# A change to a kernel

A Trainium2 kernel in raw Bass. Each change is traced through the code before it is run; then its result is given, and at the end why.

## The inputs

From the reference program:

~~~python
kernel_name = 'mk_adaln_ffn_d2_seqx_r8_c1b74d'
~~~

The reference program's inputs, by name, type and shape:

~~~text
x: float32 [16, 128, 128]
cond_256: float32 [16, 32]
L0_cond_Wqkv: float32 [384, 128]
L0_cond_bqkv: float32 [384]
L0_cond_Wout: float32 [128, 128]
L0_cond_bout: float32 [128]
L0_cond_Wc1: float32 [128, 160]
L0_cond_bc1: float32 [128]
L0_cond_Wc2: float32 [16, 128]
L0_cond_bc2: float32 [16]
L0_cond_We1: float32 [128, 32]
L0_cond_be1: float32 [128]
L0_cond_We2: float32 [128, 128]
L0_cond_be2: float32 [128]
L0_cond_ln_g: float32 [128]
L0_cond_ln_b: float32 [128]
L0_ffn_w_q: float32 [128, 2048]
L0_ffn_bn_gamma: float32 [2048]
L0_ffn_bn_beta: float32 [2048]
L0_ffn_keys: float32 [8, 32, 2, 128]
L0_ffn_down_embed: float32 [1024, 128]
L0_ffn_up_embed: float32 [1024, 128]
L1_cond_rms_w: float32 [128]
L1_cond_wg_W: float32 [128, 8]
L1_cond_wg_b: float32 [8]
L1_cond_gg_W: float32 [32, 8]
L1_cond_gg_b: float32 [8]
L1_cond_W1: float32 [8, 128, 256]
L1_cond_b1: float32 [8, 256]
L1_cond_W2: float32 [8, 256, 256]
L1_cond_b2: float32 [8, 256]
L1_cond_W3: float32 [8, 256, 128]
L1_cond_b3: float32 [8, 128]
L1_ffn_Wg: float32 [128, 8]
L1_ffn_W1: float32 [8, 128, 512]
L1_ffn_b1: float32 [8, 512]
L1_ffn_W2: float32 [8, 512, 128]
L1_ffn_b2: float32 [8, 128]
~~~

## The kernel

This version passes the check below. Parts that the changes do not touch are left out, as marked.

~~~python
from contextlib import ExitStack
import numpy as np
import concourse.bass as bass
from concourse import mybir
F32 = mybir.dt.float32
U32 = mybir.dt.uint32
ALU = mybir.AluOpType
ACT = mybir.ActivationFunctionType
AX_X = mybir.AxisListType.X
P = 128
B = 16
NH, HD = 16, 8
# ... lines 13 to 15 left out
PH = 8
NK = 32
NE = 8
# ... lines 19 to 22 left out
RING = 8
COLS_A = dict(wqT=128, wkT=128, wvT=128, bq=1, bk=1, head_of=16, woT=128, wo=128, wc1T=128, wc2T=16,
              we2T=128, peT=128, ident=128, bout=1, bc1=1, be1=1, gamma=16, beta=16, keysT=512)
# ... lines 26 to 44 left out
def program(nc, xtok, xT, pA, pL, pC, pR, p8, wq, wqT, down, up, w1, w2, w3, f1, f2, out):
# ... lines 46 to 51 left out
    with ExitStack() as ctx:
        def sb(name, shape, dt=F32):
            return ctx.enter_context(nc.sbuf_tensor(name, shape, dt))
        def sem(name):
            return ctx.enter_context(nc.semaphore(name))
        x_all = sb("x_all", [P, B, P])
        x1T_all = sb("x1T_all", [P, TOK])
        downT = sb("downT", [P, NK * NK])
        up_sb = sb("up_sb", [P, PH, P])
# ... lines 61 to 67 left out
        ident = sb("ident", [P, P])
# ... lines 69 to 76 left out
        region = sb("region", [P, 2 * RING, 1024])
        flat = region[:, :, :].rearrange("p a n -> p (a n)")
        used = [0]
        def part(n):
            used[0] += n
            assert used[0] <= 2 * RING * 1024
# ... lines 83 to 116 left out
        S = [region[:, n, :] for n in range(RING)]
        E = [region[:, RING + n, :] for n in range(RING)]
        x1s = [sb(f"x1s{a}", [P, P]) for a in range(2)]
        sim = [sb(f"sim{a}", [P, 16, NK]) for a in range(2)]
        top_keys = sb("top_keys", [P, 16, 8])
        pairs = sb("pairs", [P, PH, 8, 8])
        top = [sb(f"top{a}", [P, PH, 8]) for a in range(2)]
        neg_max = [sb(f"neg_max{a}", [P, PH]) for a in range(2)]
        dtop = sb("dtop", [P, PH, 8])
# ... lines 126 to 131 stand in the diff
        G = [G_both[:, 1024 * a:1024 * a + 1024] for a in range(2)]
        D = [W_both[:, 512 * r:512 * r + 512] for r in range(FG)]
        ET = [G_both[:, 512 * r:512 * r + 512] for r in range(FG)]
        o_c, T = W_both[:, :], G_both[:, :]
        PT = sb("PT", [P, 1024])
        x2s = [sb(f"x2s{a}", [P, P]) for a in range(2)]
# ... lines 138 to 156 left out
        pick = sb("pick", [P, 2, NE])
        cw = sb("cw", [P, 2, NE])
        cwT = sb("cwT", [NE, 2 * P])
        unused = sb("unused", [P, 1])
# ... lines 161 to 166 stand in the diff
        pe_setup, dve_setup, act_setup, pool_setup = (sem(n + "_setup") for n in ("pe", "dve", "act", "pool"))
        pe_norm, dve_norm, pool_norm, act_norm = (sem(n + "_norm") for n in ("pe", "dve", "pool", "act"))
        s_x = sem("s_x")
        s_qk, s_proj = sem("s_qk"), sem("s_proj")
# ... lines 171 to 174 left out
        s_S, s_mx, s_D, s_E, s_T, s_ET, s_pv = (sem("att_" + n) for n in ("S", "mx", "D", "E", "T", "ET", "pv"))
# ... lines 176 to 179 left out
        t_top, t_ez, t_zs, t_rz = (sem("t_" + n) for n in ("top", "ez", "zs", "rz"))
        t_Hp, t_G = sem("t_Hp"), sem("t_G")
        t_P, t_Tp, t_PT, t_x2p, t_x2, t_xst, t_ssq, t_trp, t_x2T = (
            sem("t_" + n) for n in ("P", "Tp", "PT", "x2p", "x2", "xst", "ssq", "trp", "x2T"))
        h_S, h_E, h_me, h_w = sem("h_S"), sem("h_E"), sem("h_me"), sem("h_w")
        e_h1, e_r1, e_h2, e_r2, e_hf, e_g = (sem("e_" + n) for n in ("h1", "r1", "h2", "r2", "hf", "g"))
        e_y, e_acc = sem("e_y"), sem("e_acc")
# ... lines 187 to 189 left out
        g_cw, g_cwTp, g_cwT, g_bias, g_badd, g_cTp, g_cT = (
            sem("g_" + n) for n in ("cw", "cwTp", "cwT", "bias", "badd", "cTp", "cT"))
        tables = sem("tables")
        g_out = sem("g_out")
        def wait(eng, s, value):
            if not isinstance(value, int) or value > 0:
                eng.wait_ge(s, value)
        def col(ap, i):
            return ap[:, ds(i, 1)] if not isinstance(i, int) else ap[:, i:i + 1]
        def cols(ap, i, n=P):
            return ap[:, ds(i * n, n)] if not isinstance(i, int) else ap[:, i * n:(i + 1) * n]
        def tile_of(ap, t):
            if isinstance(t, int):
                return ap[:, t, :]
            return ap[:, ds(t, 1), :].rearrange("p a n -> p (a n)")
        block = ctx.enter_context(nc.Block())
        @block.sync
        def _(sp):
# ... lines 208 to 213 left out
            sp.dma_start(ident[:, :], pA[:, A_AT["ident"][0]:A_AT["ident"][1]]).then_inc(ld_l, 16)
# ... lines 215 to 217 left out
            for dst, src in ((downT[:, :], down), (x_all[:, :, :], xtok.rearrange("b s e -> s b e")),
# ... lines 219 to 228 left out
            def store(Gn):
                sp.wait_ge(e_acc, 16 * Gn + 16)
# ... lines 231 to 237 left out
        def _(pool):
# ... lines 239 to 249 left out
            def values(b):
# ... lines 251 to 253 left out
                pool.tensor_tensor(heads(v_aug)[:, :, 0:HD], heads(v_stage), heads(R("bv")), ALU.add).then_inc(s_v, 1)
# ... lines 255 to 260 left out
            def head_keys(b):
                pool.wait_ge(s_q, b + 1)
                for r in range(FG):
                    wait(pool, s_S, FG * (b - 1) + r + 1)
                    pool.tensor_tensor(k_heads[:, 512 * r:512 * r + 512].rearrange("p (g n) -> p g n", g=FG),
                                       kT.unsqueeze(1).broadcast_to([P, FG, P]),
                                       A("head_of", FG * r, FG * r + FG).unsqueeze(2).broadcast_to([P, FG, P]),
                                       ALU.mult).then_inc(s_kh, 1)
            def stage_x1(t, a):
                wait(pool, t_Hp, 2 * t - 2)
                pool.tensor_copy(x1s[a][:, :], cols(x1T_all, t)).then_inc(t_x1s, 1)
# ... lines 272 to 279 left out
            def attend(b, more):
# ... lines 281 to 283 left out
                if more:
# ... lines 285 to 295 left out
            def pair_scores(t, a, h):
                hs = 8 * t + h
                if h == 0:
                    pool.wait_ge(t_simr, t + 1)
                wait(pool, h_me, hs - RING + 1)
                pool.tensor_tensor(
                    S[h].rearrange("p (i j) -> p i j", i=NK),
                    sim[a][:, h, :].unsqueeze(2).broadcast_to([P, NK, NK]),
# ... lines 304 to 311 stand in the diff
                pool.tensor_copy(tile_of(x_all, t), x2s[a][:, :]).then_inc(t_xst, 1)
            for c in range(4):
                pool.wait_ge(dve_norm, NORM_DVE.index(f"vareps{c}") + 1)
                pool.tensor_tensor(rstd[:, 4 * c:4 * c + 4], small[:, 4 * c:4 * c + 4], mhalf[:, 0:4],
                                   ALU.pow).then_inc(pool_norm, 1)
            def turn(g, peer, new, more=True):
                t = 2 * g
                if peer and new:
                    pair_scores(t, 0, 7)
                if new:
                    weigh(t - 1, 1)
                if more:
                    stage_x1(t + 2, 0)
                if new:
# ... lines 326 to 328 left out
                if not peer:
# ... lines 330 to 333 left out
                if more:
# ... lines 335 to 337 left out
                if more:
# ... lines 339 to 348 left out
            turn(NG - 1, True, True, more=False)
            turn(NG, False, True, more=False)
        @block.tensor
        def _(pe):
            def mm(o, l, r, start=True, stop=True):
                return pe.matmul(o, l, r, start=start, stop=stop)
# ... lines 355 to 357 left out
            mm(bank(7, 0, B), C("wc1c"), C("csT")).then_inc(pe_setup, 1)
            mm(bank(6, 0, B), C("we1T"), C("csT")).then_inc(pe_setup, 1)
            pe.wait_ge(dve_setup, DVE_SETUP.index("gate_rhs") + 1)
            mm(bank(5, 0, P), ones[0:CD, :], gate_rhs[0:CD, :]).then_inc(pe_setup, 1)
            pe.wait_ge(act_setup, 1)
            mm(banks[0:B, 1, 0:P], thT[:, 0:B], A("we2T")).then_inc(pe_setup, 1)
            def project(b):
                pe.wait_ge(s_x, b + 1)
                wait(pe, s_q, b)
                mm(bank(0, 0, P), A("wqT"), xTs)
                mm(bank(0, P, 2 * P), A("wkT"), xTs).then_inc(s_qk, 1)
                wait(pe, s_tanh, b)
                mm(bank(7, 0, P), xTs, A("wvT"))
                mm(bank(7, P, 2 * P), A("wc1T"), xTs).then_inc(s_proj, 1)
            def coherence(b):
                pe.wait_ge(s_tanh, b + 1)
                wait(pe, s_tl, b)
                mm(bank(1, 0, NH), thT, A("wc2T")).then_inc(s_coh, 1)
            def scores(b, r):
# ... lines 377 to 379 left out
                mm(bank(2 + r), qT, k_heads[:, 512 * r:512 * r + 512]).then_inc(s_S, 1)
            def transposes(b, r):
                pe.wait_ge(s_E, FG * b + r + 1)
                for g in range(FG):
                    m = pe.transpose(banks[:, 2 + r, P * g:P * g + P], D[r][:, P * g:P * g + P], A("ident"))
                m.then_inc(s_T, 1)
            def values(b, r):
                pe.wait_ge(s_ET, FG * b + r + 1)
                for g in range(FG):
                    h = FG * r + g
                    m = mm(bank(6, 9 * h, 9 * h + 9), ET[r][:, P * g:P * g + P], v_aug[:, 9 * h:9 * h + 9])
                m.then_inc(s_pv, 1)
            def out_T(b):
                pe.wait_ge(s_os, b + 1)
                pe.transpose(bank(6, 144, 272), o_s, A("ident")).then_inc(s_oTp, 1)
            def out_proj(b):
                pe.wait_ge(s_oT, b + 1)
                mm(bank(6, 144, 272), A("woT"), oT).then_inc(s_x1p, 1)
            def out_query(c, to):
                mm(bank(to), A("wo"), wq_sb[:, 512 * c:512 * c + 512]).then_inc(pe_setup, 1)
            def first_inputs(c):
# ... lines 401 to 407 left out
                mm(bank(c), x1s[0][:, :], downT[:, 512 * c:512 * c + 512]).then_inc(t_Hp, 1)
            def attend(b, more, project_more, first=False):
                transposes(b, 0)
                transposes(b, 1)
                if not more:
# ... lines 413 to 425 left out
                if more:
# ... lines 427 to 431 left out
                mm(bank(6, 384, 512), ones, v_aug.rearrange("p (h d) -> p h d", d=9)[:, :, 0:HD]).then_inc(s_vs, 1)
                for r in range(FG):
                    values(b, r)
                    if more and r < FG - 1:
# ... lines 436 to 438 left out
                if more:
# ... lines 440 to 445 left out
            pe.transpose(bank(1, 0, B), field_b[0:B, :], A("ident")[0:B, 0:B]).then_inc(pe_setup, 1)
# ... lines 447 to 449 left out
            mm(banks[0:B, 6, 0:P], fpT, A("peT")).then_inc(pe_setup, 1)
            out_query(1, 3)
            pe.wait_ge(dve_setup, DVE_SETUP.index("fa") + 1)
            pe.transpose(bank(1, 0, B), fa[0:B, :], A("ident")[0:B, 0:B]).then_inc(pe_setup, 1)
# ... lines 454 to 469 left out
            def cov_U(c):
                mm(bank(2 + c), cov, U[:, 512 * c:512 * c + 512]).then_inc(pe_norm, 1)
            def variance(c):
                wait_norm(f"T{c}")
                for k in range(4):
                    m = mm(bank(2 + c, k, k + 1), T[:, P * (4 * c + k):P * (4 * c + k + 1)], ones[:, 0:1])
                m.then_inc(pe_norm, 1)
            def folded_keys(c):
                wait_norm(f"ka{c}")
                for k in range(4 * c, 4 * c + 4):
                    m = mm(bank(2 + c // 2, NK * (k % 8), NK * (k % 8) + NK), wqT_sb[:, P * k:P * k + P],
# ... lines 481 to 484 left out
            mm(bank(7, 0, P), mean_bc, A("ident")).then_inc(pe_norm, 1)
            pe.wait_ge(s_x1, B)
            for t in range(B):
                if t % 4 == 0:
                    wait_norm(f"centred{t // 4}")
                m = mm(bank(6, 0, P), o_c[:, P * t:P * t + P], o_c[:, P * t:P * t + P],
# ... lines 491 to 500 left out
            mm(bank(7), ones, kb, start=True, stop=False)
# ... lines 502 to 507 left out
            mm(bank(7), x1neg, weff[:, :], start=False, stop=True).then_inc(pe_norm, 1)
            def key_scores(t, a):
                pe.wait_ge(t_x1s, t + 1)
                wait(pe, t_simr, t)
# ... lines 512 to 531 stand in the diff
                    m = mm(bank(6, 0, P), PT[:, P * c:P * c + P], up_sb[:, c, :], start=(c == 0), stop=(c == 7))
                m.then_inc(t_x2p, 1)
            def x2_T(t, a):
                pe.wait_ge(t_x2, t + 1)
                pe.transpose(bank(6, P, 2 * P), x2s[a][:, :], ident[:, :]).then_inc(t_trp, 1)
            def gate1(Gn):
                pe.wait_ge(t_x2T, 2 * Gn + 2)
                wait(pe, g_badd, 2 * Gn)
                for a in range(2):
                    m = mm(bank(7, 8 * a, 8 * a + 8), x2T[:, P * a:P * a + P], L("wgr"))
                m.then_inc(g_g1p, 1)
            def gate2(Gn):
                pe.wait_ge(g_cT, Gn + 1)
                for a in range(2):
                    m = mm(bank(7, 8 * a, 8 * a + 8), cT[:, P * a:P * a + P], L("wgf"))
                m.then_inc(g_g2p, 1)
            def weights_cwT(n):
                pe.wait_ge(g_cw, n + 1)
                for a in range(2):
                    m = pe.transpose(banks[0:NE, 7, P * a:P * a + P], cw[:, a, :], ident[:, :])
                m.then_inc(g_cwTp, 1)
            def weighted_bias(n, name):
                lo, hi = E_AT[name]
                pe.wait_ge(g_cwT, n + 1)
                for a in range(2):
                    m = mm(bank(7, 256 + P * a, 384 + P * a), cwT[:, P * a:P * a + P], epack[:, lo:hi])
                m.then_inc(g_bias, 1)
            def hidden1(Gn, e):
# ... lines 560 to 563 left out
                for n in range(2):
                    m = mm(bank(2, 256 * n, 256 * n + 256), w1_sb[:, e, P * n:P * n + P], x2T[:, :])
                m.then_inc(e_h1, 1)
            def hidden2(Gn, e):
                pe.wait_ge(e_r1, 8 * Gn + e + 1)
                wait(pe, e_r2, 8 * Gn + e)
                for n in range(2):
                    for k in range(2):
                        m = mm(bank(3, 256 * n, 256 * n + 256), w2_sb[:, e, k, P * n:P * n + P], H1[e % 2][:, k, :],
# ... lines 573 to 583 stand in the diff
                for b in range(2):
                    if e == 0:
                        pe.wait_ge((e_r1, e_r2)[b], 8 * Gn + 8)
                    else:
                        pe.wait_ge(e_g, 16 * Gn + 2 * e - 1 + b)
                    for f in range(2 * b, 2 * b + 2):
                        m = mm(bank(2 + b, 256 * (f % 2), 256 * (f % 2) + 256), f1_sb[:, e, P * f:P * f + P], cT[:, :])
                    m.then_inc(e_hf, 1)
            def sum_T(Gn):
                pe.wait_ge(e_acc, 16 * Gn + 8)
                for a in range(2):
                    m = pe.transpose(bank(7, P * a, P * a + P), acc[:, a, :], ident[:, :])
# ... lines 596 to 602 left out
            key_scores(0, 0)
            key_scores(1, 1)
            def turn(g, peer, new, old, more=True):
                t, G1, G2 = 2 * g, g - 1, g - 2
                for s in range(16):
                    if s < 4 and old:
# ... lines 609 to 614 stand in the diff
                        weights_cwT(2 * G2 + 1)
# ... lines 616 to 622 stand in the diff
                        key_scores(t + 2, 0)
                    if s == 4 and new:
                        gate1(G1)
                        hidden1(G1, 0)
                    if s == 4 and old:
                        outputs2(G2, 7)
                    if 4 <= s < 12 and new:
                        e = s - 4
                        if e < 7:
# ... lines 632 to 637 stand in the diff
                    if s == 8 and new:
                        weights_cwT(2 * G1)
# ... lines 640 to 647 stand in the diff
                            x2_T(t, 0)
                        if new:
                            outputs1(G1, 7)
                        if peer:
# ... lines 652 to 669 stand in the diff
            with pe.Fori(2, NG - 1) as g:
                turn(g, True, True, True)
            turn(NG - 1, True, True, True, more=False)
            turn(NG, False, True, True, more=False)
            turn(NG + 1, False, False, True, more=False)
        @block.scalar
        def _(act):
            act.wait_ge(pe_setup, 2)
            act.activation(thT[:, 0:B], bank(6, 0, B), ACT.Relu, bias=A("be1")).then_inc(act_setup, 1)
            def projected(b):
# ... lines 680 to 686 left out
                act.activation(v_stage, bank(7, 0, P), ACT.Copy).then_inc(s_vst, 1)
                wait(act, s_coh, b)
                act.activation(thT, bank(7, P, 2 * P), ACT.Tanh, bias=col(hidb, b)).then_inc(s_tanh, 1)
            def exps(b, r):
                act.wait_ge(s_D, FG * b + r + 1)
                act.activation(D[r], D[r], ACT.Exp, scale=float(HD) ** -0.5).then_inc(s_E, 1)
            def probs_T(b, r):
                act.wait_ge(s_T, FG * b + r + 1)
                wait(act, s_pv, FG * (b - 1) + r + 1)
                act.activation(ET[r], bank(2 + r), ACT.Copy).then_inc(s_ET, 1)
            def out_T(b):
                act.wait_ge(s_oTp, b + 1)
                wait(act, s_x1p, b)
                act.activation(oT, bank(6, 144, 272), ACT.Copy, accum_out=col(o_sum, b)).then_inc(s_oT, 1)
# ... lines 701 to 704 left out
            def out_query(c):
                act.wait_ge(pe_setup, PE_SETUP.index(f"U{c}") + 1)
                act.activation(U[:, 512 * c:512 * c + 512], bank((2, 3, 1, 0)[c]), ACT.Copy).then_inc(act_setup, 1)
            def attend(b, more, project_more, first=False):
# ... lines 709 to 721 left out
                act.activation(ec, tl, ACT.Exp, scale=-1.0).then_inc(s_ec, 1)
                if more:
# ... lines 724 to 731 left out
            act.activation(field_a[0:B, :], banks[0:B, 6, 0:P], ACT.Exp, bias=small[0:B, 10:11],
# ... lines 733 to 742 left out
            out_T(B - 1)
            out_x1(B - 1)
            def exp_pairs(t, a, h):
                hs = 8 * t + h
# ... lines 747 to 773 stand in the diff
            def squares(t, a):
                act.wait_ge(t_x2, t + 1)
                wait(act, t_ssq, t)
                act.activation(square[:, :], x2s[a][:, :], ACT.Square, accum_out=ssq[:, a:a + 1]).then_inc(t_ssq, 1)
            def x2_T(t, a, Gn):
                act.wait_ge(t_trp, t + 1)
                wait(act, e_h1, 8 * Gn)
                act.activation(x2T[:, P * a:P * a + P], bank(6, P, 2 * P), ACT.Copy).then_inc(t_x2T, 1)
# ... lines 782 to 788 left out
            def sum_T(Gn):
                act.wait_ge(g_cTp, Gn + 1)
                wait(act, e_hf, 16 * Gn)
                act.activation(cT[:, :], bank(7, 0, 256), ACT.Copy).then_inc(g_cT, 1)
# ... lines 793 to 795 left out
            def gate2_exp(Gn):
                act.wait_ge(g_g2p, Gn + 1)
                act.activation(lexp[:, :, :].rearrange("p a e -> p (a e)"), bank(7, 0, 16), ACT.Exp,
                               scale=-1.0).then_inc(g_exp2, 1)
# ... lines 800 to 806 left out
            def hidden_f(Gn, e):
                for b in range(2):
# ... lines 809 to 811 left out
                    for f in range(2 * b, 2 * b + 2):
                        m = act.activation(HF[e % 2][:, f, :], bank(2 + b, 256 * (f % 2), 256 * (f % 2) + 256),
                                           ACT.Gelu_apprx_tanh, bias=L("bf", 4 * e + f, 4 * e + f + 1))
                    m.then_inc(e_g, 1)
# ... lines 816 to 822 stand in the diff
            exp_top(0)
            for h in range(4):
                exp_pairs(0, 0, h)
            EXPS = {4: [5], 5: [6, 7], 6: [8], 7: [9, 10], 8: [11, 12], 9: [13], 10: [14, 15], 11: [16, 17],
                    12: [18, 19]}
            def turn(g, peer, new, old, more=True):
                t, G1, G2 = 2 * g, g - 1, g - 2
                for s in range(16):
# ... lines 831 to 837 stand in the diff
                    if s == 4 and peer:
                        exp_pairs(t, 0, 4)
                    if s == 4 and new:
                        hidden1(G1, 0)
                    if s == 4 and peer:
                        exp_top(t + 1)
                    if 4 <= s < 11 and new:
# ... lines 845 to 862 stand in the diff
                        squares(t, 0)
                    if s == 12 and new:
# ... lines 865 to 876 stand in the diff
                turn(g, True, True, True)
            turn(NG - 1, True, True, True, more=False)
            turn(NG, False, True, True, more=False)
            turn(NG + 1, False, False, True, more=False)
        @block.vector
        def _(v):
# ... lines 883 to 890 left out
            v.tensor_tensor(gate_rhs[0:CD, :].rearrange("p (b o) -> p b o", b=B), cs, gg, ALU.mult).then_inc(dve_setup, 1)
            v.wait_ge(pe_setup, 1)
            v.tensor_scalar(hidb, bank(7, 0, B), A("bc1"), None, ALU.add).then_inc(dve_setup, 1)
            v.tensor_tensor(gate_rows, R("wgb"), R("ggb"), ALU.add).then_inc(dve_setup, 1)
            setup_done("gate_rows")
            v.wait_ge(pe_setup, PE_SETUP.index("gate_bias") + 1)
            v.tensor_tensor(gate_bias[:, :, :], bank(5, 0, P).rearrange("p (b o) -> p b o", b=B),
                            gate_rows.unsqueeze(1).broadcast_to([P, B, NE]), ALU.add).then_inc(dve_setup, 1)
            v.wait_ge(pe_setup, PE_SETUP.index("field2") + 1)
            v.tensor_tensor(field_a[0:B, :], banks[0:B, 1, 0:P], R("be2", B), ALU.add).then_inc(dve_setup, 1)
# ... lines 901 to 905 left out
            v.tensor_scalar(small[0:B, 8:9], small[0:B, 7:8], 1e-5, None, ALU.add).then_inc(dve_setup, 1)
            v.wait_ge(pool_setup, 5)
            v.tensor_scalar(field_b[0:B, :], field_a[0:B, :], small[0:B, 6:7], small[0:B, 9:10],
                            ALU.subtract, ALU.mult).then_inc(dve_setup, 1)
            setup_done("f3")
            v.tensor_tensor(field_a[0:B, :], field_b[0:B, :], R("ln_g", B), ALU.mult).then_inc(dve_setup, 1)
            setup_done("f4g")
            v.tensor_tensor(field_b[0:B, :], field_a[0:B, :], R("ln_b", B), ALU.add).then_inc(dve_setup, 1)
# ... lines 914 to 916 left out
            v.tensor_reduce(small[0:B, 10:11], banks[0:B, 6, 0:P], AX_X, ALU.max, negate=True).then_inc(dve_setup, 1)
# ... lines 918 to 920 left out
            v.tensor_scalar(fa[0:B, :], field_a[0:B, :], small[0:B, 12:13], FIELD, ALU.mult, ALU.mult).then_inc(dve_setup, 1)
# ... lines 922 to 942 left out
            def attend(b, more):
                v.wait_ge(s_coh, b + 1)
                wait(v, s_ec, b)
                v.tensor_tensor(tl, bank(1, 0, NH), R("bc2"), ALU.add).then_inc(s_tl, 1)
                if more:
                    shifted_scores(b + 1)
                v.wait_ge(s_ec, b + 1)
                v.tensor_scalar(cden, ec, 1e-8 / (1 - FIELD), (1 + 1e-8) / (1 - FIELD), ALU.mult, ALU.add).then_inc(s_cden, 1)
# ... lines 951 to 953 left out
                v.tensor_tensor(zden.unsqueeze(2), o9[:, :, HD:HD + 1], cden.unsqueeze(2), ALU.mult).then_inc(s_zd, 1)
# ... lines 955 to 957 left out
                v.tensor_tensor(o_n.rearrange("p (h d) -> p h d", d=HD), o9[:, :, 0:HD],
                                rz_att.unsqueeze(2).broadcast_to([P, NH, HD]), ALU.mult).then_inc(s_on, 1)
# ... lines 960 to 963 left out
                v.scalar_tensor_tensor(o_s, bank(6, 384, 512), col(fas, b), o_n, ALU.mult, ALU.add).then_inc(s_os, 1)
# ... lines 965 to 974 left out
            v.tensor_reduce(small[:, 16:17], o_sum, AX_X, ALU.add).then_inc(dve_norm, 1)
            norm_done("mean_col")
            v.tensor_scalar(mean_bc, ones, small[:, 16:17], 1.0 / TOK, ALU.mult, ALU.mult).then_inc(dve_norm, 1)
# ... lines 978 to 984 left out
            v.tensor_reduce(small[:, 17:18], x1_sum, AX_X, ALU.add).then_inc(dve_norm, 1)
            norm_done("x1mean")
            v.tensor_scalar(x1neg, ones, small[:, 17:18], -1.0 / TOK, ALU.mult, ALU.mult).then_inc(dve_norm, 1)
            k3 = lambda ap: ap.rearrange("p (c k) -> p c k", k=NK)
            v.tensor_tensor(k3(kb), k3(A("keysT")), A("beta").unsqueeze(2).broadcast_to([P, 16, NK]), ALU.mult).then_inc(dve_norm, 1)
            v.wait_ge(ld_l, 48)
            v.tensor_scalar(L("wgr"), L("wgr"), L("rms"), None, ALU.mult).then_inc(dve_norm, 1)
            v.wait_ge(pe_norm, NORM_PE.index("cov") + 1)
            v.tensor_scalar(cov, bank(6, 0, P), 1.0 / TOK, None, ALU.mult).then_inc(dve_norm, 1)
            def products(c):
                v.wait_ge(pe_norm, NORM_PE.index(f"CU{c}") + 1)
                v.tensor_tensor(T[:, 512 * c:512 * c + 512], bank(2 + c), U[:, 512 * c:512 * c + 512],
                                ALU.mult).then_inc(dve_norm, 1)
            def variance(c):
                v.wait_ge(pe_norm, NORM_PE.index(f"var{c}") + 1)
                v.tensor_scalar(small[:, 4 * c:4 * c + 4], bank(2 + c, 0, 4), 1e-5, None, ALU.add).then_inc(dve_norm, 1)
            def scaled_keys(c):
                v.wait_ge(pool_norm, c + 1)
                v.tensor_tensor(scale_a[:, 4 * c:4 * c + 4], rstd[:, 4 * c:4 * c + 4], A("gamma", 4 * c, 4 * c + 4),
                                ALU.mult).then_inc(dve_norm, 1)
                norm_done(f"scale{c}")
                v.tensor_tensor(k3(ka[:, P * c:P * c + P]), k3(A("keysT", P * c, P * c + P)),
                                scale_a[:, 4 * c:4 * c + 4].unsqueeze(2).broadcast_to([P, 4, NK]), ALU.mult).then_inc(dve_norm, 1)
# ... lines 1008 to 1022 left out
            def key_sums(t, a):
                v.wait_ge(t_simp, t + 1)
                wait(v, h_S, 8 * t - 8)
                v.tensor_tensor(sim[a][:, :, :].rearrange("p c k -> p (c k)"), bank(6), sim_bias[:, :],
                                ALU.add).then_inc(topk, 1)
# ... lines 1028 to 1033 left out
            def pair_sums():
                v.wait_ge(topk, 2)
                v.tensor_tensor(pairs[:, :, :, :],
                                top_keys[:, 0:PH, :].unsqueeze(3).broadcast_to([P, PH, 8, 8]),
                                top_keys[:, PH:16, :].unsqueeze(2).broadcast_to([P, PH, 8, 8]), ALU.add).then_inc(topk, 1)
            def top_pairs(t, a):
                v.wait_ge(topk, 3)
                for h in range(PH):
                    m = v.max(top[a][:, h, :], pairs[:, h, :, :].rearrange("p a b -> p (a b)"))
# ... lines 1043 to 1046 left out
                v.tensor_scalar(neg_max[a][:, :].unsqueeze(2), top[a][:, :, 0:1], -1.0, None, ALU.mult).then_inc(t_sim, 1)
                wait(v, t_ez, t)
                v.tensor_tensor(dtop[:, :, :], top[a][:, :, :], top[a][:, :, 0:1].broadcast_to([P, PH, 8]),
                                ALU.subtract).then_inc(t_top, 1)
            def top_sums(t, a):
                v.wait_ge(t_ez, t + 1)
# ... lines 1053 to 1078 stand in the diff
                v.tensor_scalar(msq[:, :], ssq[:, :], 1.0 / P, 1e-6, ALU.mult, ALU.add).then_inc(g_msq, 1)
            def logits(Gn):
                v.wait_ge(g_rms, Gn + 1)
                v.wait_ge(g_g1p, Gn + 1)
                wait(v, g_exp1, Gn)
                for a in range(2):
                    m = v.scalar_tensor_tensor(lg[:, a, :], bank(7, 8 * a, 8 * a + 8), rms[:, a:a + 1],
                                               tile_of(gate_bias, 2 * Gn + a), ALU.mult, ALU.add)
# ... lines 1087 to 1094 left out
            def exp_sum(Gn):
                v.wait_ge(g_exp1, Gn + 1)
                v.tensor_reduce(lsum[:, :], lexp[:, :, :], AX_X, ALU.add).then_inc(gate, 2)
# ... lines 1098 to 1100 left out
            def probabilities():
                v.wait_ge(gate, 5)
                v.tensor_tensor(prob[:, :, :], lexp[:, :, :], lmax[:, :].unsqueeze(2).broadcast_to([P, 2, NE]),
                                ALU.mult).then_inc(gate, 1)
            def sigmoid_den(Gn):
                v.wait_ge(g_exp2, Gn + 1)
                v.tensor_scalar(lg[:, :, :], lexp[:, :, :], 1.0, None, ALU.add).then_inc(gate, 5)
# ... lines 1108 to 1120 left out
            def index_values():
                v.wait_ge(gate, 8)
                v.tensor_copy(bestf[:, :, :], besti[:, :, :]).then_inc(gate, 1)
            def picks(n):
                v.wait_ge(gate, 9)
                wait(v, g_cwTp, n)
                wait(v, e_acc, 8 * n)
                for a in range(2):
                    v.scalar_tensor_tensor(pick[:, a, :], iota8[:, :], bestf[:, a, 0:1], prob[:, a, :], ALU.is_equal, ALU.mult)
                for a in range(2):
                    m = v.scalar_tensor_tensor(cw[:, a, :], iota8[:, :], bestf[:, a, 1:2], prob[:, a, :], ALU.is_equal, ALU.mult)
                m.then_inc(gate, 1)
            def gate_weights():
                v.wait_ge(gate, 10)
                v.sem_clear(gate)
                v.tensor_tensor(cw[:, :, :], cw[:, :, :], pick[:, :, :], ALU.add).then_inc(g_cw, 1)
            def weights_T(n):
                v.wait_ge(g_cwTp, n + 1)
                wait(v, g_bias, n)
                v.tensor_copy(cwT[:, :], banks[0:NE, 7, 0:2 * P]).then_inc(g_cwT, 1)
            def add_bias(Gn, layer):
                dst = (acc, acc_f)[layer]
                v.wait_ge(g_bias, 2 * Gn + layer + 1)
                v.wait_ge(e_acc, 16 * Gn + 8 * layer + 5)
                v.tensor_tensor(dst[:, :, :], bank(7, 256, 512).rearrange("p (a n) -> p a n", a=2), dst[:, :, :],
                                ALU.add).then_inc(g_badd, 1)
            def add_expert(Gn, n):
                e, layer = n % 8, n // 8
                v.wait_ge(e_y, 16 * Gn + n + 1)
                if n == 0:
                    wait(v, g_cTp, Gn)
                if n == 8:
                    wait(v, g_out, 32 * Gn)
                    v.wait_ge(t_xst, 2 * Gn + 2)
                if e == 0:
                    v.wait_ge(g_cw, 2 * Gn + 1 + layer)
                elif e == 5:
                    v.wait_ge(g_badd, 2 * Gn + 1 + layer)
                else:
# ... lines 1160 to 1166 stand in the diff
                        base = tile_of(x_all, 2 * Gn + a) if n == 8 else dst[:, a, :]
                        m = v.scalar_tensor_tensor(dst[:, a, :], y, weight, base, ALU.mult, ALU.add)
                m.then_inc(e_acc, 1)
            key_sums(0, 0)
            top_keys_of(0, 0)
            pair_sums()
            top_pairs(0, 0)
# ... lines 1174 to 1190 stand in the diff
                        mean_square(G1)
                    if s == 4 and more:
                        key_sums(t + 2, 0)
# ... lines 1194 to 1199 stand in the diff
                        add_peer(t - 1, 1)
                    if s == 11 and peer:
                        add_peer(t, 0)
                    if new:
# ... lines 1204 to 1206 left out
                        if s == 9:
                            weights_T(2 * G1)
                        if s == 11:
                            add_bias(G1, 0)
# ... lines 1211 to 1227 stand in the diff
                            logit_max()
                            minus_logit_max()
                        if s == 5:
                            exp_sum(G1)
                            exp_recip()
                        if s == 6:
                            two_best_at()
                            index_values()
                            picks(2 * G1)
                            gate_weights()
# ... lines 1238 to 1253 stand in the diff
                        if s == 10:
# ... lines 1255 to 1260 stand in the diff
                            top_sums(t + 1, 1)
            turn(0, True, False, False)
            turn(1, True, True, False)
            with v.Fori(2, NG - 1) as g:
                turn(g, True, True, True)
            turn(NG - 1, True, True, True, more=False)
            turn(NG, False, True, True, more=False)
            turn(NG + 1, False, False, True, more=False)
def kernel(**inputs):
# ... lines 1270 to 1283 left out
    pA = side(dict(
# ... lines 1285 to 1287 left out
        peT=pe.T, ident=_np.eye(P, dtype=f32), bout=c0("bout"), bc1=c0("bc1"), be1=c0("be1"),
# ... lines 1289 to 1314 left out
~~~

## The check

Each version is built for the chip and then run in the instruction-level simulator with its race detector on. The run must end, and the outputs must be finite and agree with the reference within bounds. A version can fail by a data race, a semaphore race, a deadlock, NaN or inf, wrong values, a read of memory that it has not written, or a refusal by the build. The simulator fills memory that was never written with NaN and refuses most reads of bytes that still belong to an earlier tile.

## Change 1, to the kernel above

~~~diff
--- before.py
+++ after.py
@@ -126,6 +126,7 @@
         etop = sb("etop", [P, PH, 8])
         zsum = sb("zsum", [P, PH])
         rz = [sb(f"rz{a}", [P, PH]) for a in range(2)]
+        rz_rel = [sb(f"rz_rel{a}", [P, PH]) for a in range(2)]
         W_both = sb("W_both", [P, 2048])
         G_both = sb("G_both", [P, 2048])
         W = [W_both[:, 1024 * a:1024 * a + 1024] for a in range(2)]
@@ -161,6 +162,7 @@
         banks = ctx.enter_context(nc.psum_tensor("banks", [P, 8, 512], F32))
         def bank(n, a=0, b=512):
             return banks[:, n, a:b]
+        masked = banks[:, 0:2, :].rearrange("p c n -> p (c n)")
         ld_a, ld_c, ld_r, ld_x0, ld_x, ld_wq, ld_wqT = (
             sem("ld_" + n) for n in ("a", "c", "r", "x0", "x", "wq", "wqT"))
         ld_w, ld_l = sem("ld_w"), sem("ld_l")
@@ -304,8 +306,8 @@
                     sim[a][:, PH + h, :].unsqueeze(1).broadcast_to([P, NK, NK]),
                     ALU.add).then_inc(h_S, 1)
             def weigh(t, a):
-                pool.wait_ge(h_w, 8 * t + 8)
-                pool.wait_ge(t_G, t + 1)
+                pool.wait_ge(h_w, 7 * t + 7)
+                pool.wait_ge(t_G, 2 * t + 2)
                 pool.tensor_tensor(W[a], W[a], G[a], ALU.mult).then_inc(t_P, 1)
             def keep_x2(t, a):
                 pool.wait_ge(t_x2, t + 1)
@@ -512,20 +514,20 @@
                 wait(pe, t_x2T, t - 2)
                 mm(bank(6), x1s[a][:, :], weff[:, :]).then_inc(t_simp, 1)
             def expert_inputs(t, a, c):
-                if c == 0:
-                    wait(pe, t_G, t)
-                    wait(pe, t_PT, t - 1)
-                mm(bank(c), x1s[a][:, :], downT[:, 512 * c:512 * c + 512]).then_inc(t_Hp, 1)
-            def weights_T(t, a):
+                wait(pe, t_G, 2 * t + c)
+                if a == 1:
+                    wait(pe, t_PT, 2 * t)
+                mm(bank(5), x1s[a][:, :], downT[:, 512 * c:512 * c + 512]).then_inc(t_Hp, 1)
+            def weights_T(t, a, c):
                 pe.wait_ge(t_P, t + 1)
                 if a == 1:
-                    pe.wait_ge(t_G, min(t + 2, B) if isinstance(t, int) else t + 2)
-                wait(pe, t_PT, t)
-                for c in range(8):
-                    m = pe.transpose(bank(c // 4, P * (c % 4), P * (c % 4) + P), W[a][:, P * c:P * c + P], ident[:, :])
+                    pe.wait_ge(t_G, min(2 * t + 4, 2 * B) if isinstance(t, int) else 2 * t + 4)
+                wait(pe, t_PT, 2 * t + c)
+                for k in range(4):
+                    m = pe.transpose(bank(5, P * k, P * k + P), W[a][:, 512 * c + P * k:512 * c + P * k + P], ident[:, :])
                 m.then_inc(t_Tp, 1)
             def peer_out(t):
-                pe.wait_ge(t_PT, t + 1)
+                pe.wait_ge(t_PT, 2 * t + 2)
                 wait(pe, t_x2T, t)
                 wait(pe, t_simr, min(t + 3, B) if isinstance(t, int) else t + 3)
                 for c in range(8):
@@ -573,11 +575,10 @@
                                start=(k == 0), stop=(k == 1))
                 m.then_inc(e_h2, 1)
             def outputs(Gn, n, weights, hidden, e, parts):
-                wait(pe, e_acc, 16 * Gn + n - 1)
+                wait(pe, e_acc, 16 * Gn + n)
                 for a in range(2):
                     for c in range(parts):
-                        m = mm(bank(4 + n % 2, P * a, P * a + P),
-                               hidden[:, c, P * a:P * a + P], weights[:, e, c, :],
+                        m = mm(bank(4, P * a, P * a + P), hidden[:, c, P * a:P * a + P], weights[:, e, c, :],
                                start=(c == 0), stop=(c == parts - 1))
                 m.then_inc(e_y, 1)
             def hidden_f(Gn, e):
@@ -609,6 +610,8 @@
                         hidden_f(G2, s + 4)
                     if s == 3 and new:
                         x2_T(t - 1, 1)
+                    if s == 1 and new:
+                        weights_T(t - 1, 1, 0)
                     if s < 4 and old:
                         outputs2(G2, s + 3)
                     if s == 0 and old:
@@ -616,7 +619,7 @@
                     if s == 2 and old:
                         weighted_bias(2 * G2 + 1, "b2f")
                     if s == 1 and new:
-                        weights_T(t - 1, 1)
+                        weights_T(t - 1, 1, 1)
                     if s == 2 and new:
                         peer_out(t - 1)
                     if s == 4 and more:
@@ -632,6 +635,8 @@
                             hidden1(G1, e + 1)
                         if e >= 2:
                             outputs1(G1, e - 2)
+                        if s == 10 and peer:
+                            weights_T(t, 0, 1)
                         hidden2(G1, e)
                         if e == 7:
                             outputs1(G1, 6)
@@ -640,8 +645,10 @@
                     if s == 10 and new:
                         weighted_bias(2 * G1, "b3")
                     if s == 9 and peer:
-                        weights_T(t, 0)
+                        weights_T(t, 0, 0)
                     if s == 10 and peer:
+                        if not new:
+                            weights_T(t, 0, 1)
                         peer_out(t)
                     if s == 12:
                         if peer:
@@ -652,18 +659,18 @@
                             expert_inputs(t + 1, 1, 0)
                         if new:
                             sum_T(G1)
-                        if peer:
-                            expert_inputs(t + 1, 1, 1)
-                        if new:
                             gate2(G1)
                             hidden_f(G1, 0)
-                    if s == 13 and more:
-                        key_scores(t + 3, 1)
+                    if s == 14 and more:
+                        expert_inputs(t + 2, 0, 0)
                     if s > 12 and new:
                         hidden_f(G1, s - 12)
                         outputs2(G1, s - 13)
+                    if s == 13 and peer:
+                        expert_inputs(t + 1, 1, 1)
                     if s == 14 and more:
-                        expert_inputs(t + 2, 0, 0)
+                        key_scores(t + 3, 1)
+                    if s == 15 and more:
                         expert_inputs(t + 2, 0, 1)
             turn(0, True, False, False)
             turn(1, True, True, False)
@@ -747,27 +754,20 @@
                 act.wait_ge(h_S, hs + 1)
                 if h == 0:
                     act.wait_ge(t_top, t + 1)
-                wait(act, h_w, hs - RING + 1)
+                wait(act, h_me, hs - RING + 1)
                 act.activation(E[h], S[h], ACT.Exp, bias=neg_max[a][:, h:h + 1]).then_inc(h_E, 1)
-            def first_weights(t, a):
-                act.wait_ge(h_me, 8 * t + 1)
-                act.wait_ge(t_rz, t + 1)
-                act.wait_ge(h_w, 8 * t)
-                wait(act, t_Tp, t - 1)
-                act.activation(W[a], E[0], ACT.Copy, scale=rz[a][:, 0:1]).then_inc(h_w, 1)
             def exp_top(t):
                 act.wait_ge(t_top, t + 1)
                 wait(act, t_zs, t)
                 act.activation(etop[:, :, :], dtop[:, :, :], ACT.Exp).then_inc(t_ez, 1)
-            def expert_inputs(t, a):
-                act.wait_ge(t_Hp, 2 * t + 2)
+            def expert_inputs(t, a, c, n=5):
+                act.wait_ge(t_Hp, 2 * t + c + 1)
                 wait(act, t_P, t - 1)
-                act.activation(G[a], banks[:, 0:2, :].rearrange("p c n -> p (c n)"),
-                               ACT.Gelu_apprx_tanh).then_inc(t_G, 1)
-            def weights_T(t):
-                act.wait_ge(t_Tp, t + 1)
+                act.activation(G[a][:, 512 * c:512 * c + 512], bank(n), ACT.Gelu_apprx_tanh).then_inc(t_G, 1)
+            def weights_T(t, c):
+                act.wait_ge(t_Tp, 2 * t + c + 1)
                 wait(act, t_x2p, t)
-                act.activation(PT[:, :], banks[:, 0:2, :].rearrange("p c n -> p (c n)"), ACT.Copy).then_inc(t_PT, 1)
+                act.activation(PT[:, 512 * c:512 * c + 512], bank(5), ACT.Copy).then_inc(t_PT, 1)
             def load_table(function, n):
                 wait(act, tables, n)
                 act.activation(unused[:, :], ident[:, 0:1], function).then_inc(tables, 1)
@@ -816,7 +816,8 @@
             act.wait_ge(ld_l, 48)
             load_table(ACT.Gelu_apprx_tanh, 0)
             act.wait_ge(pe_norm, NORM_PE.index("var3") + 1)
-            expert_inputs(0, 0)
+            expert_inputs(0, 0, 0, n=0)
+            expert_inputs(0, 0, 1, n=1)
             act.wait_ge(pe_norm, NORM_PE.index("weff0") + 1)
             act.activation(weff[:, 0:256], bank(2, 0, 256), ACT.Copy).then_inc(act_norm, 1)
             load_table(ACT.Exp, 1)
@@ -831,7 +832,8 @@
                     if s < 4 and old:
                         hidden_f(G2, s + 4)
                     if s == 1 and new:
-                        weights_T(t - 1)
+                        weights_T(t - 1, 0)
+                        weights_T(t - 1, 1)
                     if s == 3 and new:
                         x2_T(t - 1, 1, G1)
                         squares(t - 1, 1)
@@ -845,18 +847,18 @@
                         hidden1(G1, s - 3)
                     if s == 5 and new:
                         gate1_exp(G1)
+                    if s == 10 and peer:
+                        weights_T(t, 1)
                     if s == 11 and more:
                         exp_top(t + 2)
                     if peer:
                         for h in EXPS.get(s, []):
                             if h < 16 or more:
                                 exp_pairs(t + h // 8, h // 8 % 2, h % 8)
-                    if s == 9 and peer:
-                        first_weights(t + 1, 1)
                     if 4 <= s < 12 and new:
                         hidden2(G1, s - 4)
                     if s == 9 and peer:
-                        weights_T(t)
+                        weights_T(t, 0)
                     if s == 12 and peer:
                         x2_T(t, 0, g)
                         wait(act, g_msq, g)
@@ -865,12 +867,16 @@
                         sum_T(G1)
                         gate2_exp(G1)
                         load_table(ACT.Gelu_apprx_tanh, g + 1)
+                    if s == 12 and peer:
+                        expert_inputs(t + 1, 1, 0)
+                    if s == 14 and more:
+                        expert_inputs(t + 2, 0, 0)
                     if s >= 12 and new:
                         hidden_f(G1, s - 12)
-                    if s == 12 and peer:
-                        expert_inputs(t + 1, 1)
-                    if s == 14 and more:
-                        expert_inputs(t + 2, 0)
+                    if s == 13 and peer:
+                        expert_inputs(t + 1, 1, 1)
+                    if s == 15 and more:
+                        expert_inputs(t + 2, 0, 1)
             turn(0, True, False, False)
             turn(1, True, True, False)
             with act.Fori(2, NG - 1) as g:
@@ -1053,26 +1059,32 @@
                 v.tensor_reduce(zsum[:, :], etop[:, :, :], AX_X, ALU.add).then_inc(t_zs, 1)
                 v.wait_ge(t_zs, t + 1)
                 v.reciprocal(rz[a][:, :], zsum[:, :]).then_inc(t_rz, 1)
+                v.wait_ge(t_rz, 2 * t + 1)
+                v.tensor_scalar(rz_rel[a][:, :], rz[a][:, :], zsum[:, 0:1], None, ALU.mult).then_inc(t_rz, 1)
             def mask(t, a, h):
                 hs = 8 * t + h
                 v.wait_ge(h_E, hs + 1)
-                v.scalar_tensor_tensor(E[h], S[h], top[a][:, h, 7:8], E[h], ALU.is_ge, ALU.mult).then_inc(h_me, 1)
+                if h == 0:
+                    wait(v, t_Tp, 2 * t - 2)
+                    v.scalar_tensor_tensor(W[a], S[h], top[a][:, h, 7:8], E[h], ALU.is_ge, ALU.mult).then_inc(h_me, 1)
+                    return
+                if h == 1:
+                    v.wait_ge(t_G, 2)
+                wait(v, h_w, 7 * t + h - 1)
+                v.scalar_tensor_tensor(masked, S[h], top[a][:, h, 7:8], E[h], ALU.is_ge, ALU.mult).then_inc(h_me, 1)
             def add_weights(t, a, h):
-                hs = 8 * t + h
-                v.wait_ge(h_me, hs + 1)
-                if h == 0:
-                    v.wait_ge(t_rz, t + 1)
-                    wait(v, t_Tp, t - 1)
-                    v.tensor_scalar(W[a], E[h], rz[a][:, 0:1], None, ALU.mult).then_inc(h_w, 1)
-                else:
-                    v.wait_ge(h_w, hs)
-                    v.scalar_tensor_tensor(W[a], E[h], rz[a][:, h:h + 1], W[a], ALU.mult, ALU.add).then_inc(h_w, 1)
+                v.wait_ge(h_me, 8 * t + h + 1)
+                if h == 1:
+                    v.wait_ge(t_rz, 2 * t + 2)
+                v.scalar_tensor_tensor(W[a], masked, rz_rel[a][:, h:h + 1], W[a], ALU.mult, ALU.add).then_inc(h_w, 1)
             def add_peer(t, a):
                 v.wait_ge(t_x2p, t + 1)
                 wait(v, t_xst, t - 1)
                 wait(v, t_ssq, t - 1)
                 wait(v, t_trp, t - 1)
-                v.tensor_tensor(x2s[a][:, :], bank(6, 0, P), tile_of(x_all, t), ALU.add).then_inc(t_x2, 1)
+                v.wait_ge(t_rz, 2 * t + 2)
+                v.scalar_tensor_tensor(x2s[a][:, :], bank(6, 0, P), rz[a][:, 0:1], tile_of(x_all, t),
+                                       ALU.mult, ALU.add).then_inc(t_x2, 1)
             def mean_square(Gn):
                 v.wait_ge(t_ssq, 2 * Gn + 2)
                 wait(v, g_rms, Gn)
@@ -1160,7 +1172,7 @@
                     v.wait_ge(e_acc, 16 * Gn + n)
                 dst = (acc, acc_f)[layer]
                 for a in range(2):
-                    y, weight = bank(4 + n % 2, P * a, P * a + P), cw[:, a, e:e + 1]
+                    y, weight = bank(4, P * a, P * a + P), cw[:, a, e:e + 1]
                     if n == 0:
                         m = v.tensor_scalar(dst[:, a, :], y, weight, None, ALU.mult)
                     else:
@@ -1174,17 +1186,14 @@
             key_sums(1, 1)
             top_keys_of(1, 1)
             top_sums(0, 0)
-            ADDS = {6: [0], 7: [1], 8: [2], 9: [3], 10: [4], 11: [5], 14: [8], 15: [9]}
-            OLD_ADDS = {0: [10], 1: [11], 2: [12], 3: [13], 4: [14, 15]}
+            ADDS1 = {6: 0, 7: 1, 8: 2, 9: 3, 10: 4, 11: 5, 12: 7}
+            ADDS2, OLD_ADDS2 = {14: 8, 15: 9}, {0: 10, 1: 11, 2: 12, 3: 13, 4: 14}
             def turn(g, peer, new, old, more=True):
                 t, G1, G2 = 2 * g, g - 1, g - 2
                 for s in range(16):
                     if s == 12:
-                        if peer:
-                            add_weights(t + 1, 1, 3)
                         if new:
                             add_expert(G1, 6)
-                            add_expert(G1, 7)
                     if s == 4 and peer:
                         top_pairs(t + 1, 1)
                     if s == 4 and new:
@@ -1194,6 +1203,19 @@
                         top_keys_of(t + 2, 0)
                     if peer:
                         mask(t + s // 8, s // 8, s % 8)
+                    if old and s == 3:
+                        add_bias(G2, 1)
+                    if old and s in OLD_ADDS2:
+                        add_expert(G2, OLD_ADDS2[s])
+                    if new and s == 14:
+                        index_values()
+                        picks(2 * G1 + 1)
+                        gate_weights()
+                    if new and s in ADDS2:
+                        add_expert(G1, ADDS2[s])
+                    if peer:
+                        if s % 8:
+                            add_weights(t + s // 8, s // 8, s % 8)
                     if s == 3 and peer:
                         pair_sums()
                     if s == 3 and new:
@@ -1211,17 +1233,8 @@
                         if s == 13:
                             sigmoid_den(G1)
                             sigmoid()
-                        if s == 14:
-                            index_values()
-                            picks(2 * G1 + 1)
-                    if s == 14 and more:
+                    if s == 15 and more:
                         top_keys_of(t + 3, 1)
-                    if s == 3 and old:
-                        add_bias(G2, 1)
-                    if peer and s not in (0, 9, 12):
-                        add_weights(t + (s - 1) // 8, (s - 1) // 8, (s - 1) % 8)
-                    if new and s == 0:
-                        add_weights(t - 1, 1, 7)
                     if new:
                         if s == 4:
                             logits(G1)
@@ -1238,16 +1251,12 @@
                         if s == 13:
                             two_best()
                             two_best_at()
-                        if s == 14:
-                            gate_weights()
                     if s == 1 and old:
                         weights_T(2 * G2 + 1)
-                    if old:
-                        for n in OLD_ADDS.get(s, []):
-                            add_expert(G2, n)
-                    if new:
-                        for n in ADDS.get(s, []):
-                            add_expert(G1, n)
+                    if old and s == 4:
+                        add_expert(G2, 15)
+                    if new and s in ADDS1:
+                        add_expert(G1, ADDS1[s])
                     if more:
                         if s == 9:
                             pair_sums()
@@ -1255,6 +1264,7 @@
                             top_pairs(t + 2, 0)
                         if s == 13:
                             top_sums(t + 2, 0)
+                        if s == 14:
                             key_sums(t + 3, 1)
                     if peer:
                         if s == 6:
~~~

### Trace

1. The hunks in order.
- `rz_rel`: two [128, 8] SBUF tiles, 64 B per partition.
- `masked`: a view of PSUM banks 0 and 1.
- Pool `weigh`: waits `h_w` 7t+7 and `t_G` 2t+2.
- PE `expert_inputs`, `weights_T`: 512-column halves, all in bank 5; `t_G`, `t_PT`, `t_Tp` count two per tile.
- PE `outputs`: only bank 4, waits `e_acc` 16Gn+n.
- PE turn: halves placed at s = 1, 9, 10, 12 to 15; `key_scores(t+3, 1)` moves from s 13 to s 14.
- ACT: `first_weights` goes; `exp_pairs` waits `h_me`; halves; preamble reads banks 0 and 1.
- DVE: `rz_rel`, `mask` into `W[a]` or `masked`, `add_weights`, `add_peer` scaled by `rz`.
- DVE turn: expert adds, bias, picks and key work reordered.

2. Is the arithmetic the same? Head 0 enters W unscaled. Head h enters with `rz_rel` = rz_h · z_0. `add_peer` multiplies by rz_0 = 1/z_0, giving rz_h for each head. The G product, transposes and matmul are linear in W, so x2 agrees.

3. Does anyone write `rz_rel` before its read? `top_sums` writes it after `v.wait_ge(t_rz, 2 * t + 1)`, and t_rz ends at 2t+2. `add_weights` h=1 and `add_peer` wait 2t+2. Overwriting: rz[0] for t+2 comes at s=13, after `add_peer(t, 0)` at s=11; rz[1] for t+1 comes at s=6, after `add_peer(t - 1, 1)`. `rz_rel[0]` is last read at s=7.

4. Counts of `h_w`: seven per tile. Mask h waits 7t+h-1, so for t=0, h=1: 0; h=7: 6; for t=1, h=1: 7, which is tile 0 complete. Thus `masked` is never overwritten before its add. Add h waits `h_me` 8t+h+1, and mask h itself waited for add h-1, so W is ordered. The pair sits at the same s, mask first, and s%8 = 0 has no add. `weigh` at 7t+7 sees all seven.

5. Is W free when mask 0 writes it? `wait(v, t_Tp, 2 * t - 2)`: tile t-2 has raised t_Tp to 2(t-2)+2 = 2t-2. At t=0 and 1 nothing is waited, but W aliases `o_c`; DVE has already waited for "cov", whose matmuls read `o_c`. The E ring: mask is now the last reader of E[h], and `wait(act, h_me, hs - RING + 1)` covers exactly mask hs-8. S is guarded in `pair_scores` by the same count.

6. Are banks 0 and 1 free for `masked`? The last PE writes shown are `first_inputs`, read by ACT in `expert_inputs(0, 0, 0, n=0)` and n=1, which bring t_G to 2. `v.wait_ge(t_G, 2)` at h=1 stands before every write to `masked`. Afterwards only DVE touches these banks. Legality: mask has two SBUF inputs starting at partition 0 and a 4-byte PSUM output; the add has one PSUM tensor input. The Trainium skill's PSUM page allows one PSUM tensor input to a VectorE instruction and 4-byte writes, so both are legal.

7. Bank 5, PE order in a middle turn, say t=4: s1 `weights_T(3)` halves, s9 and s10 `weights_T(4)` halves, s12 and s13 inputs of tile 5, s14 and s15 inputs of tile 6.
- `weights_T(3,1,0)` waits t_G 10 = tile 4 complete, and t_PT 6.
- Its second half waits t_PT 7.
- `weights_T(4,0,0)` waits t_PT 8, the second 9.
- Inputs of 5: t_G 10 and t_PT 10, then t_G 11.
- Inputs of 6: t_G 12, 13.

Each write follows the previous evacuation, so no PE and ACT access meet in the bank. The last tile, 15: t_G min(34, 32) = 32. The transposes here do not accumulate, so start flags do no harm.

8. Can ACT supply these in its order? s9 `weights_T(t, 0)` after `hidden2`; s10 `weights_T(t, 1)` before the exps. PE at s10 issues `hidden1(7)`, `outputs1(4)`, then the second half: it needs ACT s9 only. Turn 0 has no `new`, and the `if not new` branch supplies the second half once. At s12 ACT evacuates half 0 of t+1; PE s13 needs it. ACT s13 half 1; PE s14 half 0 of t+2, issued before `hidden_f`; ACT s14 reads it before its own `hidden_f`; s15 likewise. At s1 ACT does both halves, and PE's second half lies after `outputs2(G2, 4)`, which needs add 11.

9. Could the single bank 4 deadlock? Output n needs add n-1, add n needs output n.
- s6 to s11: outputs 0 to 5, each after output 0 awaiting an add one step earlier; output 6 at PE s11 needs add 5, at the end of DVE s11, whose bias needs `weighted_bias` at PE s10.
- s12: add 6 first, output 7, add 7 at the end; then `sum_T` waits 16G+8.
- s13: output 8. DVE s14: `picks` needs 8 adds, `gate_weights`, then add 8; PE s14 output 9 waits for it.
- s15 add 9, output 10; next turn s0 add 10 and output 11; s1 add 11 and output 12; s2 add 12, output 13, then the bias; s3 bias needs 13 adds, which s2 gave, then add 13; output 14.
- s4: add 14, output 15, add 15 at the end.

DVE at s4 runs `key_sums(t + 2, 0)` before add 14, and PE issues `key_scores(t + 2, 0)` before output 15, so no circle. DVE s3 puts add 13 before `add_peer`, and its output was issued at PE s2, ahead of `x2_T(t - 1, 1)`. Output 0 of the next group at s6 follows add 15 at s4.

10. The moved keys: PE s14 `key_scores(t + 3, 1)` waits t_x1s, whose staging waits t_Hp 2t+4, met at PE s13. It waits t_x2T t+1 from ACT s12. DVE `key_sums(t + 3, 1)` at s14 lies after add 8, which output 9 ahead of `key_scores` needs. `top_keys_of` follows at s15, and `pair_sums` in the next turn at s3, so the topk sequence keeps its order.

11. One open place: the pool lines 335 to 348, which place `stage_x1(t + 3, 1)` among `pair_scores(t + 2, 0, h)`, are left out. The second t_Hp half now depends on ACT s12, after exps 18 and 19; if staging preceded the scores for those, a circle would arise. Nothing printed shows this.

12. PT: writes wait `t_x2p` t, and `peer_out` waits t_PT 2t+2. G: each half waits t_P t-1, so `weigh(t-2)` has read it. Both counts agree.

13. No fault is found. The riskiest new access is DVE writing `masked` in banks that PE and ACT used, closed by `v.wait_ge(t_G, 2)` and `wait(v, h_w, 7 * t + h - 1)`. The remaining doubt is a deadlock through the unseen pool order. The forecast is a pass.

Verdict before the run: it passes the check (chance of passing: 84 in 100).

### Result

The version passed the check. It also gave the right result on a Trainium2 chip.

## Why change 1 passed

A near version failed with a data race:

~~~text
PsumBankConflict: PSUM bank conflict (core 0): DVE READ(banks) and the earlier PE WRITE(banks) both use PSUM bank 4, partitions 0-31, and nothing orders them: the earlier instruction is PE instruction #847 and engine DVE is only synchronized with PE instructions through #837.
Prior Instruction I-1019 :  PE Matmult out=[dt.float32@banks_set+2432:[[4096, 128], [1, 128]]] in=[dt.float32@w3_sb_set+384:[[2048, 128], [1, 128]], dt.float32@H2_1_set+384:[[512, 128], [1, 128]]] start_tensor_calc=False stop_tensor_calc=True tile_size=(128, 128) tile_position=(0, 0)  update:S[e_y]++1
[cut]
~~~

From that version to this one (the hunks that bear on the fault; 5 others are left out):

~~~diff
--- before.py
+++ after.py
@@ -576,9 +576,8 @@
                 m.then_inc(e_h2, 1)
             def outputs(Gn, n, weights, hidden, e, parts):
-                wait(pe, e_acc, 16 * Gn + n - 1)
+                wait(pe, e_acc, 16 * Gn + n)
                 for a in range(2):
                     for c in range(parts):
-                        m = mm(bank(4, 256 * (n % 2) + P * a, 256 * (n % 2) + P * a + P),
-                               hidden[:, c, P * a:P * a + P], weights[:, e, c, :],
+                        m = mm(bank(4, P * a, P * a + P), hidden[:, c, P * a:P * a + P], weights[:, e, c, :],
                                start=(c == 0), stop=(c == parts - 1))
                 m.then_inc(e_y, 1)
@@ -1174,5 +1173,5 @@
                 dst = (acc, acc_f)[layer]
                 for a in range(2):
-                    y, weight = bank(4, 256 * (n % 2) + P * a, 256 * (n % 2) + P * a + P), cw[:, a, e:e + 1]
+                    y, weight = bank(4, P * a, P * a + P), cw[:, a, e:e + 1]
                     if n == 0:
                         m = v.tensor_scalar(dst[:, a, :], y, weight, None, ALU.mult)
~~~

The easiest place to break is bank 4, where PE writes every expert output and DVE reads it back. With one bank, output n must not start until add n-1 has finished reading. `wait(pe, e_acc, 16 * Gn + n)` holds that, because adds 0 to n-1 of the group bring `e_acc` to exactly 16·Gn+n. In the other direction, `add_expert` waits `e_y` at 16·Gn+n+1.

The near version kept the two outputs in the two halves of bank 4 and waited only for 16·Gn+n-1. Output n could then run while add n-1 still read the other half. Its message fits: the PE write at offset 2432 is 4·512+256+128, the odd half with a=1, and `w3_sb_set+384` is expert 1, c=1, so the write is output 1. The DVE instruction is not named; it is likely add 0 reading the even half.

The deciding rule is in the Trainium skill's PSUM page: two engines on one bank and quadrant collide even at disjoint columns. The message's bank 4, partitions 0-31, agrees. In the kernel before the change, `bank(4 + n % 2, ...)` put neighbouring outputs in different banks, so waiting for add n-2 was enough.

The trace in hindsight. The forecast was right. Step 9 decided it: "Output n needs add n-1, add n needs output n" is the order that keeps bank 4 safe. It was tested there for deadlock only; that the same wait prevents a bank collision was never said. One detail of step 8 is false: "s15 likewise" does not hold, because at s15 both PE and ACT place the second half of tile t+2 after their `hidden_f`. The two engines still agree in order, so the conclusion stands. Step 6 rests partly on left-out lines for which writes touched banks 0 and 1 last. Step 11 left the Pool order of `stage_x1` open; the pass settles that no deadlock occurs there in this build.

To carry over. When a double-buffered PSUM output is folded into one bank, recount the writer's wait so that it covers the immediately preceding read; separate column halves of one bank do not replace that wait.
